# A change to a kernel

A Trainium2 kernel in raw Bass. Each change is traced through the code before it is run; then its result is given, and at the end why.

## The inputs

From the reference program:

~~~python
kernel_name = 'mk_macaron_d2_jaxref_r4_067d3d'
~~~

The reference program's inputs, by name, type and shape:

~~~text
L0_attn_x: float32 [2, 2048, 256]
L0_attn_Wq: float32 [256, 256]
L0_attn_bq: float32 [256]
L0_attn_Wk: float32 [256, 256]
L0_attn_bk: float32 [256]
L0_attn_Wv: float32 [256, 256]
L0_attn_bv: float32 [256]
L0_attn_Wo: float32 [256, 256]
L0_attn_bo: float32 [256]
L0_ffn_gate_weight: float32 [64, 256]
L0_ffn_e_bias: float32 [64]
L0_ffn_w1: float32 [64, 128, 256]
L0_ffn_w2: float32 [64, 256, 128]
L0_ffn_w3: float32 [64, 128, 256]
L0_ffn_shared_gate: float32 [256, 256]
L0_ffn_shared_up: float32 [256, 256]
L0_ffn_shared_down: float32 [256, 256]
L1_attn_Wq1: float32 [256, 256]
L1_attn_Wq2: float32 [256, 256]
L1_attn_Wk1: float32 [256, 256]
L1_attn_Wk2: float32 [256, 256]
L1_attn_Wv: float32 [256, 512]
L1_attn_Wc: float32 [512, 256]
L1_attn_lq1: float32 [16, 16]
L1_attn_lk1: float32 [16, 16]
L1_attn_lq2: float32 [16, 16]
L1_attn_lk2: float32 [16, 16]
L1_ffn_gate_w: float32 [256, 32]
L1_ffn_shared_gate_w: float32 [256, 512]
L1_ffn_shared_up_w: float32 [256, 512]
L1_ffn_shared_down_w: float32 [512, 256]
L1_ffn_routed_gate_w: float32 [32, 256, 512]
L1_ffn_routed_up_w: float32 [32, 256, 512]
L1_ffn_routed_down_w: float32 [32, 512, 256]
~~~

## The kernel

This version passes the check below. Parts that the changes do not touch are left out, as marked.

~~~python
import math
from contextlib import ExitStack
import numpy as np
import concourse.bass as bass
import concourse.mybir as mybir
from concourse.alu_op_type import AluOpType as ALU
ACT = mybir.ActivationFunctionType
AX = mybir.AxisListType
F32 = mybir.dt.float32
F16 = mybir.dt.float16
BF16 = mybir.dt.bfloat16
I32 = mybir.dt.int32
P = 128
B, S, H = 2, 2048, 256
T = B * S
NT = T // P
BLK = 512
# ... lines 18 to 21 left out
NEG_BIG = -3.0e38
# ... lines 23 to 31 left out
NHEAD, DH = 16, 16
SLOPES = [(2.0 ** -0.5) * (2.0 ** -0.5) ** i for i in range(NHEAD)]
LAMBDA_INIT = 0.8 - 0.6 * math.exp(-0.3 * (2 - 1))
def wait_apart(eng, sem, count, *more):
    waits = [(sem, count)] + ([more] if more else [])
    if not isinstance(count, int):
        waits = [(s, eng.to_reg(c)) for s, c in waits]
        eng.wait_ge(sem, 1)
    for s, c in waits:
        eng.wait_ge(s, c)
RING = 8
def rings_of(eng, count, body, ring=RING, start=0):
    i0, i1 = start // ring, count // ring
# ... lines 45 to 50 left out
    for u in range(ring):
        body(count - ring + u, u, i1, None, ring - u)
def after(eng, sem, n, lag, first, count=lambda k: k):
    if first is None or first >= lag:
        eng.wait_ge(sem, count(n - lag + 1))
# ... lines 56 to 58 left out
    def __init__(self, eng, sem, base=0):
        self.eng, self.sem, self.n = eng, sem, base
# ... lines 61 to 87 left out
    def sb(self, name, shape, dt=F32):
        return self.stack.enter_context(self.nc.sbuf_tensor(f"{self.name}_{name}", shape, dt))
    def ps(self, name, shape, dt=F32):
        return self.stack.enter_context(self.nc.psum_tensor(f"{self.name}_{name}", shape, dt))
    def sem(self, name):
        self.sems.append(self.nc.alloc_semaphore(f"{self.name}_{name}"))
        return self.sems[-1]
def norm_phase(nc, name, x, xnT, ident, rows=None, width=0, gate=None, E=0, logits=None):
    with Scope(nc, name) as sc:
# ... lines 97 to 115 left out
        with nc.Block() as block:
# ... lines 117 to 135 left out
            def _(dve):
# ... lines 137 to 143 left out
                c.step(nc.vector.tensor_tensor(mean[:], st[:, :, 1], st[:, :, 4], ALU.add))
                c.step(nc.vector.tensor_tensor(tmp[:], st[:, :, 1], st[:, :, 4], ALU.subtract))
                c.link(nc.vector.tensor_tensor(var[:], st[:, :, 2], st[:, :, 5], ALU.add))
                c.step(nc.vector.tensor_scalar(mean[:], mean[:], 0.5, None, ALU.mult))
                c.link(nc.vector.scalar_tensor_tensor(rstd[:], tmp[:], 0.25, tmp[:], ALU.mult, ALU.mult))
                c.link(nc.vector.scalar_tensor_tensor(tmp[:], var[:], 1.0 / H, rstd[:], ALU.mult, ALU.add))
                nc.vector.tensor_scalar(var[:], tmp[:], EPS, None, ALU.add).then_inc(s_var, 1)
# ... lines 151 to 154 left out
                c.link(nc.vector.scalar_tensor_tensor(rstd[:], tmp[:], 1.5, rstd[:], ALU.add, ALU.mult))
# ... lines 156 to 273 left out
def shared_pool(nc, pool, R, n0, n1):
    def add(n, u, block):
# ... lines 276 to 278 left out
        nc.gpsimd.tensor_tensor(xb, xb, R["sd"][:, u].rearrange("p j h -> p (j h)"),
                                ALU.add).then_inc(R["s_add"], 1)
    def unit(n, u, k, first, last):
# ... lines 282 to 285 left out
        if first != n0:
            add(n - 1, 1 - u, unit_of(R, n - 1, 1 - u, k if u else k - 1)[0])
        if last == 1:
            add(n, u, unit_of(R, n, u, k)[0])
    rings_of(pool, n1, unit, 2, n0)
def shared_res(sc, nh, x, xnT, w_g, w_u, w_d):
# ... lines 292 to 299 left out
    for n in ("g", "u", "silu", "uc", "h", "d", "dc", "add"):
        R["s_" + n] = sc.sem("sh_" + n)
    return R
def positions(nc, dve, c, counts, pos, psP, psC, s_pos, s_posread, E):
    per = BLK // E
    c.link(nc.vector.memset(counts(0), 0.0))
    for r in range(NT // per):
        dve.wait_ge(s_pos, r + 1)
        for j in range(per):
            t = r * per + j
            c.link(nc.vector.tensor_tensor(counts(t + 1), counts(t), psC[:, j * E:(j + 1) * E], ALU.add))
        nc.vector.tensor_tensor(pos[:, r * BLK:(r + 1) * BLK], counts(r * per, per), psP[:],
                                ALU.add).then_inc(s_posread, 1)
# ... lines 313 to 368 left out
def slot_table(nc, dve, c, R, t1, t2, idx, NCOL):
# ... lines 370 to 373 left out
    c.link(nc.vector.scalar_tensor_tensor(t1, raw, float(T // 2), t1, ALU.add, ALU.subtract))
    c.link(nc.vector.scalar_tensor_tensor(t1, t1, R["dummy"][:, 0:1], t2, ALU.subtract, ALU.mult))
    c.link(nc.vector.tensor_scalar(idx, t1, R["dummy"][:, 0:1], None, ALU.add))
def split_slots(nc, c, slot, si, a, pf, cf):
    c.link(nc.vector.tensor_copy(si, slot))
# ... lines 379 to 382 left out
def route0_phase(nc, name, D, C, x, xnT, logits, rows, acc, idx):
    N = NT * E0
    with Scope(nc, name) as sc:
# ... lines 386 to 403 left out
        with nc.Block() as block:
# ... lines 405 to 440 left out
            def _(dve):
# ... lines 442 to 447 left out
                c.link(v.tensor_tensor(te(sfc[:]), te(scv[:]), bias[:].unsqueeze(1).broadcast_to((P, NT, E0)), ALU.add))
# ... lines 449 to 464 left out
                c.link(v.tensor_tensor(gs[:], src[:, 0:n], src[:, n:2 * n], ALU.add))
# ... lines 466 to 472 left out
                c.link(v.tensor_tensor(w1[:], w1[:], w2[:], ALU.add))
                c.link(v.tensor_reduce(te(gm[:], NG0), pair(w1), AX.X, ALU.add))
# ... lines 475 to 480 left out
                for t in range(NT):
                    last = v.match_replace(w2[:, t * E0:(t + 1) * E0], m8[:, t * 8:t * 8 + 8],
                                           w1[:, t * E0:(t + 1) * E0], NEG_BIG)
                c.link(last)
                c.link(v.tensor_scalar(sel[:], w2[:], NEG_BIG, None, ALU.is_le))
                v.tensor_copy(selh[:], sel[:]).then_inc(s_sel, 1)
                c.link(v.tensor_tensor(w1[:], scv[:], sel[:], ALU.mult))
                c.link(v.tensor_reduce(rs[:], te(w1[:]), AX.X, ALU.add))
                c.link(v.tensor_scalar(rs[:], rs[:], 1e-20, None, ALU.add))
# ... lines 490 to 496 left out
                c.link(v.tensor_tensor(te(pos[:]), te(pos[:]), C["ecol1"][:].unsqueeze(1).broadcast_to((P, NT, E0)), ALU.add))
# ... lines 498 to 501 left out
                c.link(v.tensor_scalar(m8[:], m8[:], -1.0, None, ALU.add))
# ... lines 503 to 505 left out
def experts0_phase(nc, name, D, C, x, rows, acc, idx, ident, s_g, s_s, run):
# ... lines 507 to 509 left out
    with Scope(nc, name) as sc:
# ... lines 511 to 521 left out
        s_xt, s_xe, s_h, s_sg, s_hh, s_y, s_yw = (sc.sem(n) for n in ("xt", "xe", "h", "sg", "hh", "y", "yw"))
        s_l = [sc.sem(f"l{q}") for q in range(NQ)]
        with nc.Block() as block:
# ... lines 525 to 538 left out
            def _(pool):
# ... lines 540 to 550 left out
                for n in range(E0):
                    pool.wait_ge(s_yw, n + 1)
                    for a in range(S0):
                        if n or run:
                            pool.wait_ge(s_s[a], s0 + n * 16)
                        nc.gpsimd.indirect_dma_start(
                            out=acc[a], out_offset=column(n, a), in_=y[:, n % RING, a, :], in_offset=None,
                            bounds_check=bound, oob_is_err=True, compute_op=ALU.add).then_inc(s_s[a], 16)
# ... lines 559 to 609 left out
            def _(dve):
# ... lines 611 to 626 left out
                for q in range(NQ):
                    dve.wait_ge(s_l[q], 32)
                    own = slice(q * (NT // NQ) * H, (q + 1) * (NT // NQ) * H)
                    nc.vector.tensor_tensor(x[:, own], x[:, own], x2[:, own], ALU.add)
def route1_phase(nc, name, D, C, x, xnT, logits, rows, eid, idx, dest):
    N = NT * E1
    with Scope(nc, name) as sc:
# ... lines 634 to 639 left out
        top, first, score, slot = (sc.sb(n, [P, NT]) for n in ("top", "first", "score", "slot"))
# ... lines 641 to 650 left out
        with nc.Block() as block:
# ... lines 652 to 677 left out
            def _(dve):
# ... lines 679 to 693 left out
                c.link(v.tensor_scalar(tiles[:], ce[:, N:N + E1], float(P - 1), None, ALU.add))
# ... lines 695 to 698 left out
                c.link(v.tensor_tensor_scan(cum[:], one[:], tiles[:], 0.0, ALU.mult, ALU.add))
                c.link(v.tensor_tensor(base[:], cum[:], tiles[:], ALU.subtract))
                c.link(v.tensor_scalar(base[:], base[:], float(P), None, ALU.mult))
                c.link(v.tensor_tensor(te(w1[:]), te(pos[:]), over_t(base[:]), ALU.add))
                c.link(v.tensor_tensor(w1[:], w1[:], sel[:], ALU.mult))
                c.link(v.tensor_reduce(slot[:], te(w1[:]), AX.X, ALU.add))
                split_slots(nc, c, slot[:], dest[:], (sa[:], sb_[:]), R["pf"][:], R["cf"][:])
# ... lines 706 to 708 left out
                c.link(v.tensor_reduce(w1[:, 0:NS1], cc, AX.X, ALU.add))
# ... lines 710 to 715 left out
def experts1_phase(nc, name, D, C, x, rows, routed, eid, idx, ident, s_g, s_o, run):
    g0, o0 = run * 16 * (NS1 // RING), run * 16 * (NS1 // NY1)
    FC = F1 // P
    with Scope(nc, name) as sc:
# ... lines 720 to 734 left out
        s_gs, s_xt, s_xe, s_gp, s_up, s_sg, s_hh, s_y, s_yc = (
            sc.sem(n) for n in ("gs", "xt", "xe", "gp", "up", "sg", "hh", "y", "yc"))
        quarter = lambda k, u: k * (RING // 4) + (u // 4 + 1 - RING // 4)
        with nc.Block() as block:
# ... lines 739 to 831 left out
            def _(dve):
# ... lines 833 to 847 left out
                for q in range(NQ1):
                    dve.wait_ge(s_r[q], 16)
                    own = slice(q * (NT // NQ1) * H, (q + 1) * (NT // NQ1) * H)
                    nc.vector.scalar_tensor_tensor(x[:, own], r[:, own], 0.5, x[:, own], ALU.mult, ALU.add)
LEVEL_PAIRS = ((0, 0), (0, 1), (0, 2), (1, 0), (1, 1), (2, 0))
KP = len(LEVEL_PAIRS) * DH
QB = S // BLK
KT = S // P
VW = 32
HV = 4
MASKED = -1.0e30
def project_phase(nc, name, D, xnT, mats, wv, vbias, lv, vd, center):
# ... lines 860 to 864 left out
    with Scope(nc, name) as sc:
# ... lines 866 to 883 left out
        def blocks(eng, body):
            for b in range(B):
                if b == 0:
                    for k, (m, half) in enumerate(units):
                        body(k, 0, 0, k, m, half, k)
                with eng.Fori(b == 0, QB) as i:
                    for k, (m, half) in enumerate(units):
                        body((b * QB + i) * nu + k, b, i, k, m, half, None)
        with nc.Block() as block:
            @block.sync
            def _(sp):
                for m, (wm_, b_, _s) in enumerate(mats):
# ... lines 896 to 935 left out
            def _(act):
                act.wait_ge(s_w, 16 * nw)
                if vbias is not None:
                    for m, (_w, _b, scale) in enumerate(mats):
# ... lines 940 to 953 left out
            def _(dve):
# ... lines 955 to 959 left out
                if center:
                    w3 = wv_sb[:].rearrange("p (g v) -> p g v", v=VH)
                    c.link(nc.vector.tensor_reduce(wm[:], w3, AX.X, ALU.add))
# ... lines 963 to 976 left out
                for t in range(NT):
# ... lines 978 to 983 left out
                        nc.vector.tensor_copy(vs[:, u, :, 0:VH - 1], src[:, :, 0:VH - 1]).then_inc(s_vs, 1)
                    else:
                        nc.vector.tensor_tensor(vs[:, u, :, 0:VH], src, vb[:].rearrange("p (h v) -> p h v", h=NHEAD),
                                                ALU.add).then_inc(s_vs, 1)
UNITS = [(Q, kt) for Q in range(QB) for kt in range((Q + 1) * BLK // P)]
LAST_OF = [max(j for j, (q, _) in enumerate(UNITS) if q == Q) for Q in range(QB)]
NU = len(UNITS)
NSLOT = HV * NU
def columns(Q, kt):
    return BLK - P * max(kt - Q * (BLK // P), 0)
def maxima_items():
    out = []
    for t in range(KT):
        n = (t + 1) * P
        for k0 in range(0, n, 2 * BLK):
            m = min(2 * BLK, n - k0)
            out += [(t, k0, m, (h, h + 1)) for h in (0, 2)] if m <= BLK else [(t, k0, m, (h,)) for h in range(HV)]
    return out
ITEMS = maxima_items()
NA = len(ITEMS)
COST = [m * len(heads) for _, _, m, heads in ITEMS]
KINDS = ((0, 8), (8, 4), (12, 4))
KIND_LAST = [max(i for i, it in enumerate(ITEMS) if it[0] == t0 + tc - 1) for t0, tc in KINDS]
NEXT_AT = 19 * HV
_WEIGHT = [columns(*UNITS[n // HV]) + BLK // 2 for n in range(NSLOT)]
_OWN = sum(_WEIGHT[:NEXT_AT]) / sum(_WEIGHT)
CUT = next(i for i in range(NA) if sum(COST[:i]) >= (1 - _OWN) * sum(COST))
M_LATER, K_AT, C_AT = 4, 6, 18
RING_KINDS, NRING = ("A", "M", "C"), 2
def step_order(two_maps, with_prev, with_next):
    at = {}
    put = lambda slot, *e: at.setdefault(slot, []).append(e)
    def spread(d, items, slots):
        total, weights = sum(COST[i] for i in items), sum(_WEIGHT[s] for s in slots)
        where, done, passed = 0, 0, _WEIGHT[slots[0]]
        for i in items:
            while done * weights > passed * total and where < len(slots) - 1:
                where += 1
                passed += _WEIGHT[slots[where]]
            put(slots[where], "A", (d, i))
            done += COST[i]
            if i in KIND_LAST:
                k = KIND_LAST.index(i)
                put(slots[where], "L", (d, k))
                put(slots[where] + M_LATER, "M", (d, k))
    spread(0, range(CUT, NA), range(NEXT_AT))
    if with_next:
        spread(1, range(CUT), range(NEXT_AT, NSLOT))
    if with_prev:
        put(HV * K_AT, "K", 0)
        if two_maps:
            for Q in range(QB):
                put(HV * (C_AT + 2 * Q), "C", Q)
    order = []
    for n in range(NSLOT):
        j, hh = n // HV, n % HV
        order.append(("B", (j, hh)))
        if hh == 2 and (j or with_prev):
            order.append(("V", j - 1))
        order += at.get(n, [])
    return order
FIRST_MAXIMA = [e for i in range(CUT) for e in [("A", (0, i))] + [(k, (0, KIND_LAST.index(i))) for k in "LM" if i in KIND_LAST]]
def attention_phase(nc, name, D, C, lvq, lvk, vd, yT, sums, sgn, maps, qc, kc, F, MR, s_m, st0, s_lk, lk0):
    two = maps == 2
    steps = B * NHEAD * maps // HV
    KB = F + KP
    shared = qc.shape[0] == F
    VCOL = vd.shape[-1] // KT
    YR = P // maps
    nld = 14
    SR = DH if maps == 1 else VW - 1
    SC = HV * S // P
    with Scope(nc, name) as sc:
        qx, kx = (sc.sb(n, [P, 2, HV, S], BF16) for n in ("qx", "kx"))
        vx = sc.sb("vx", [P, 2, KT, VCOL])
        pr = sc.sb("pr", [P, 2, HV, BLK])
        mx = sc.sb("mx", [P, 2, HV, KT])
        r8 = sc.sb("r8", [P, HV, 8])
        ml = [sc.sb(f"ml{k}", [P, HV * 3 * KINDS[0][1]], BF16) for k in range(len(KINDS))]
        mT = sc.sb("mT", [P, len(KINDS), P], BF16)
# ... lines 1064 to 1069 stand in the diff
        s_lq = [sc.sem(f"lq{s}") for s in range(2)]
# ... lines 1071 to 1076 stand in the diff
        NR = uses(step_order(two, True, True))
        NR0 = uses(FIRST_MAXIMA)
        NR1 = uses(step_order(two, False, True))
        NRL = uses(step_order(two, True, False))
        NK = len(KINDS)
        CH = (3, 4, 4)
        def steps_of(eng, body):
            body(0, 0, 0, False, True, NR0)
            before = NR0 + NR1 - NR
            with eng.Fori(0, (steps - 2) // 2) as i:
                body(2 * i + 1, 1, i, True, True, (2 * i + 1) * NR + before)
                body(2 * i + 2, 0, i + 1, True, True, (2 * i + 2) * NR + before)
            for st in range(steps - 1, steps):
                body(st, st % 2, st // 2, True, False, st * NR + before)
        def ring_slots(order, s):
            n, out = 0, {}
            for k, a in order:
                if k in RING_KINDS:
                    out[(k, a)] = ((n + s) % NRING, n)
                    n += 1
            return out
        def released(order, before_order, st):
            num_a, where = {}, []
            for d, o in ((-1, before_order), (0, order)):
                n = 0
                for k, a in o:
                    if k == "A":
                        n += 1
                    if k in RING_KINDS:
                        where.append((d, k, a, n))
            n_before = sum(k == "A" for k, _ in before_order)
            out = {}
            for (d, k, a, n), (_, k2, a2, _) in zip(where, where[NRING:]):
                at = st + d
                if k == "A":
                    value = (s_ar, CUT + st * NA + (n - n_before if d else n))
                elif k == "M":
                    value = (s_mT, (at + a[0]) * NK + a[1] + 1)
                else:
                    value = (s_yn, (at - 1) * QB + a + 1)
                out[(k2, a2)] = value
            own = [w for w in where if w[0] == 0]
            return {(k, a): out[(k, a)] for _, k, a, _ in own if (k, a) in out}
        def exp_slot(n, s):
            return (n + s) % 3
        with nc.Block() as block:
            @block.sync
            def _(sp):
                def load_queries(st, s):
                    for g in range(2):
                        if two:
                            lq, r0, own = lvq[g], st * (2 * DH), slice(g, HV, 2)
                        else:
                            lq, r0, own = lvq[0], st * (HV * DH) + g * 2 * DH, slice(2 * g, 2 * g + 2)
                        at = F
                        for n in (3, 2, 1):
                            for h, hh in enumerate(range(HV)[own]):
                                sp.dma_start(qx[at:at + n * DH, s, hh, :],
                                             lq[3 - n, ds(r0 + h * DH, DH), :].unsqueeze(0).broadcast_to((n, DH, S))
                                             ).then_inc(s_lq[s], 16)
                            at += n * DH
                        sp.dma_start(qx[0:F, s, own, :], qc.unsqueeze(1).broadcast_to((F, 2, S)) if shared else
                                     qc[ds((st * HV + 2 * g) * F, 2 * F), :].rearrange("(h f) s -> f h s", h=2)
                                     ).then_inc(s_lq[s], 16)
                    sp.dma_start(vx[:, s].rearrange("p k c -> p (k c)"),
                                 vd[ds(st, 1)].rearrange("g p c -> p (g c)")).then_inc(s_v[s], 16)
                def sums_out(st, s, use):
                    sp.wait_ge(s_oev, (st + 1) * QB)
                    sp.dma_start(sums[s, 0].rearrange("(r q) -> r q", q=S), osb[SR:P:VW, s, :]).then_inc(s_sd[s], 16)
                    sp.wait_ge(s_sd[s], 16 * (use + 1))
                    sp.dma_start(sm[:, s, :], sums[s, 0].rearrange("(p c) -> p c", c=SC)).then_inc(s_sm[s], 16)
                def inverses_in(st, s, use):
                    sp.wait_ge(s_rc, st + 1)
                    sp.dma_start(sums[s, 1].rearrange("(p c) -> p c", c=SC), sm[:, s, :]).then_inc(s_rd[s], 16)
                    if not two and not (isinstance(use, int) and use == 0):
                        sp.wait_ge(s_yo[s], 16 * use)
                    sp.wait_ge(s_rd[s], 16 * (use + 1))
                    for r in range(HV):
                        sp.dma_start(rec[r * VW:(r + 1) * VW, s, :],
                                     sums[s, 1][r * S:(r + 1) * S].partition_broadcast(VW)).then_inc(s_rec[s], 16)
                def result_out(st, s, Q):
                    if two:
                        sp.wait_ge(s_yn, st * QB + Q + 1)
                        sp.dma_start(yT[ds(st * YR, YR), Q * BLK:(Q + 1) * BLK], yo[0:YR, Q % 2, :]).then_inc(s_yo[Q % 2], 16)
                    elif Q == 0:
                        sp.wait_ge(s_z, st + 1)
                        sp.dma_start(yT[ds(st * YR, YR), :], rec[:, s, :]).then_inc(s_yo[s], 16)
                def body(st, s, use, prev, nxt, before):
                    if prev:
                        sums_out(st - 1, 1 - s, use + s - 1)
                    if nxt:
                        if prev:
                            sp.wait_ge(s_av, st * NU)
                        load_queries(st + 1, 1 - s)
                    if prev:
                        inverses_in(st - 1, 1 - s, use + s - 1)
                    if prev:
                        for Q in range(QB):
                            result_out(st - 1, 1 - s, Q)
                load_queries(0, 0)
                steps_of(sp, body)
                end, s = steps - 1, (steps - 1) % 2
                sums_out(end, s, end // 2)
                inverses_in(end, s, end // 2)
                for Q in range(QB):
                    result_out(end, s, Q)
                for u in range(2):
                    sp.wait_ge(s_yo[u], 16 * (steps * QB // 2 if two else steps // 2))
            @block.gpsimd
            def _(pool):
                def store_maxima(st, s, k):
                    t0, tc = KINDS[k]
                    pool.wait_ge(s_mT, st * NK + k + 1)
                    for hh in range(HV):
                        pool.dma_start(qx[MR:MR + 3, s, hh, t0 * P:(t0 + tc) * P].rearrange("l (t q) -> l t q", q=P),
                                       mT[hh * 3 * tc:(hh + 1) * 3 * tc, k, :]).then_inc(s_m[k], 16)
                def load_keys(st, s):
                    at = {3: F, 2: F + 3 * DH, 1: F + 5 * DH}
                    for g in range(2):
                        if two:
                            lk, r0, own = lvk[g], st * (2 * DH), slice(g, HV, 2)
                        else:
                            lk, r0, own = lvk[0], st * (HV * DH) + g * 2 * DH, slice(2 * g, 2 * g + 2)
                        for n in (2, 1, 3):
                            for h, hh in enumerate(range(HV)[own]):
                                pool.dma_start(kx[at[n]:at[n] + n * DH, s, hh, :],
                                               lk[0:n, r0 + h * DH:r0 + (h + 1) * DH, :]).then_inc(s_lk[s], 16)
                        pool.dma_start(kx[0:F, s, own, :], kc.unsqueeze(1).broadcast_to((F, 2, S)) if shared else
                                       kc[(st * HV + 2 * g) * F:(st * HV + 2 * g + 2) * F, :].rearrange("(h f) s -> f h s", h=2)
                                       ).then_inc(s_lk[s], 16)
                def scaled(st, s, use):
                    pool.wait_ge(s_rec[s], 16 * HV * (use + 1))
                    nc.gpsimd.tensor_tensor(rec[:, s, :], osb[:, s, :], rec[:, s, :], ALU.mult).then_inc(s_z, 1)
                def body(st, s, use, prev, nxt, before):
                    if nxt:
                        if prev:
                            pool.wait_ge(s_av, st * NU)
                        load_keys(st + 1, 1 - s)
                    store_maxima(st, s, 1)
                    if prev:
                        scaled(st - 1, 1 - s, use + s - 1)
                    store_maxima(st, s, 2)
                    if nxt:
                        store_maxima(st + 1, 1 - s, 0)
                load_keys(0, 0)
                store_maxima(0, 0, 0)
                for st in range(steps):
                    body(st, st % 2, st // 2, st > 0, st < steps - 1, None)
                scaled(steps - 1, (steps - 1) % 2, (steps - 1) // 2)
            @block.tensor
            def _(pe):
                def maxima(i, s, slot):
                    t, k0, m, heads = ITEMS[i]
# ... lines 1230 to 1241 stand in the diff
                    nc.tensor.transpose(psA[0:ml[k].shape[1], slot, 0:P // 2].bitcast(BF16), ml[k][:],
                                        C["identb"]).then_inc(s_af, 1)
                def scores(j, hh, st, s, first):
                    Q, kt = UNITS[j]
                    n = HV * j + hh
                    if hh == 0 and kt == 0 and Q != 1:
                        pe.wait_ge(s_m[max(Q - 1, 0)], 16 * HV * (st0 + st + 1))
                    if n >= 3:
                        pe.wait_ge(s_exp, st * NSLOT + n - 2)
                    elif not first:
                        pe.wait_ge(s_exp, st * NSLOT - {0: (1, 0, 0), 1: (2, 1, 0)}[s][n])
                    r = kt - Q * (BLK // P)
                    off = P * max(r, 0)
                    slot = exp_slot(n, s)
                    last = nc.tensor.matmul(psB[:, slot, off:BLK], kx[0:KB, s, hh, kt * P:(kt + 1) * P],
                                            qx[0:KB, s, hh, Q * BLK + off:(Q + 1) * BLK], start=True, stop=r < 0)
                    if r >= 0:
                        last = nc.tensor.matmul(psB[:, slot, off:off + P], C["identb"], C["maskB"],
                                                start=False, stop=True)
                    last.then_inc(s_b, 1)
                def values(j, st, s):
                    Q, kt = UNITS[j]
                    off = P * max(kt - Q * (BLK // P), 0)
                    pe.wait_ge(s_exp, st * NSLOT + HV * (j + 1))
                    if kt == 0 and not (Q == 0 and isinstance(st, int) and st == 0):
                        pe.wait_ge(s_oev, st * QB + Q)
                    for hh in range(HV):
                        vcol = (hh // maps) * VW
                        last = nc.tensor.matmul(psO[hh * VW:(hh + 1) * VW, off:BLK],
                                                vx[:, s, kt, vcol:vcol + VW], pr[:, j % 2, hh, off:BLK],
                                                start=(kt == 0), stop=(kt == (Q + 1) * (BLK // P) - 1))
                    last.then_inc(s_av, 1)
                def difference(Q, st, s, slot):
                    pe.wait_ge(s_z, st)
                    nc.tensor.matmul(psA[0:YR, slot, 0:BLK], C["merge"], rec[:, 1 - s, Q * BLK:(Q + 1) * BLK],
                                     start=True, stop=True).then_inc(s_af, 1)
                pe.wait_ge(s_lq[0], 16 * nld)
                pe.wait_ge(s_lk[0], 16 * (lk0 + nld))
                n = 0
                for k, (d, a) in FIRST_MAXIMA:
                    if k in RING_KINDS:
                        if n >= NRING:
                            p = n - NRING
                            if p == KIND_LAST[0] + 1:
                                pe.wait_ge(s_mT, 1)
                            else:
                                pe.wait_ge(s_ar, p + 1 if p <= KIND_LAST[0] else p)
                        slot = (n - NR0) % NRING
                        n += 1
                    if k == "A":
                        maxima(a, 0, slot)
                    elif k == "M":
                        levels(0, a, 0, 0, slot)
                def body(st, s, use, prev, nxt, before):
                    order = step_order(two, prev, nxt)
                    earlier = FIRST_MAXIMA if not prev else step_order(two, not isinstance(st, int), True)
                    slots, freed = ring_slots(order, s), released(order, earlier, st)
                    pe.wait_ge(s_v[s], 16 * (use + 1))
                    arrived = False
                    for k, a in order:
                        if k in RING_KINDS:
                            slot = slots[(k, a)][0]
                            pe.wait_ge(*freed[(k, a)])
                        if k == "A":
                            d, i = a
                            if d and not arrived:
                                arrived = True
                                pe.wait_ge(s_lq[1 - s], 16 * nld * (use + s + 1))
                                pe.wait_ge(s_lk[1 - s], 16 * nld * (use + s + 1) + 16 * lk0)
                            maxima(i, 1 - s if d else s, slot)
                        elif k == "M":
                            levels(*a, st, s, slot)
                        elif k == "C":
                            difference(a, st, s, slot)
                        elif k == "B":
                            scores(*a, st, s, not prev)
                        elif k == "V" and a < 0:
                            values(NU - 1, st - 1, 1 - s)
                        elif k == "V":
                            values(a, st, s)
                steps_of(pe, body)
                values(NU - 1, steps - 1, (steps - 1) % 2)
                if two:
                    for Q in range(QB):
                        pe.wait_ge(s_ar, steps * NA)
                        pe.wait_ge(s_mT, steps * NK)
                        pe.wait_ge(s_yn, (steps - 1) * QB + max(Q - NRING + 1, 0))
                        difference(Q, steps, steps % 2, (Q + NRL + 1) % NRING)
            @block.scalar
            def _(act):
                def evict(Q, st, s):
                    act.wait_ge(s_av, st * NU + LAST_OF[Q] + 1)
                    if Q == 0 and not (isinstance(st, int) and st < 2):
                        act.wait_ge(s_z, st - 1)
                    nc.scalar.copy(osb[:, s, Q * BLK:(Q + 1) * BLK], psO[:]).then_inc(s_oev, 1)
                def body(st, s, use, prev, nxt, before):
                    for j, (Q, kt) in enumerate(UNITS):
                        off = P * max(kt - Q * (BLK // P), 0)
                        if prev or j >= 2:
                            act.wait_ge(s_av, st * NU + j - 1)
                        for hh in range(HV):
                            n = HV * j + hh
                            act.wait_ge(s_b, st * NSLOT + n + 1)
                            nc.scalar.activation(pr[:, j % 2, hh, off:BLK], psB[:, exp_slot(n, s), off:BLK],
                                                 ACT.Exp).then_inc(s_exp, 1)
                        if j == 0 and prev:
                            evict(QB - 1, st - 1, 1 - s)
                        if j - 1 in LAST_OF[:-1]:
                            evict(LAST_OF.index(j - 1), st, s)
                steps_of(act, body)
                evict(QB - 1, steps - 1, (steps - 1) % 2)
            @block.vector
            def _(dve):
# ... lines 1355 to 1360 stand in the diff
                    v.tensor_reduce(out, src, AX.X, ALU.max).then_inc(s_ar, 1)
                def levels(d, k, st, reduced):
                    t0, tc = KINDS[k]
                    at, m, r = st + d, mx[:, 0, :, t0:t0 + tc], r8[:, :, 0:tc]
                    lv = ml[k][:, 0:HV * 3 * tc].rearrange("p (h l t) -> p h l t", h=HV, l=3)
                    c = Chain(dve, s_c, at * sum(CH) + sum(CH[:k]))
                    dve.wait_ge(s_ar, reduced)
                    if k:
                        c.link(v.tensor_tensor(m, m, mx[:, 1, :, t0:t0 + tc], ALU.max))
                    c.link(v.tensor_scalar(lv[:, :, 0, :], m, -1.0, None, ALU.mult))
                    c.link(v.scalar_tensor_tensor(r, m, -1.0, lv[:, :, 0, :], ALU.mult, ALU.subtract))
                    c.link(v.tensor_copy(lv[:, :, 1, :], r))
                    v.tensor_tensor(lv[:, :, 2, :], r, lv[:, :, 1, :], ALU.subtract).then_inc(s_L, 1)
                def transposed(d, k, st, slot, count):
                    n = HV * 3 * KINDS[k][1]
                    dve.wait_ge(s_af, count)
                    if d or st0 or not (isinstance(st, int) and st == 0):
                        dve.wait_ge(s_m[k], 16 * HV * (st0 + st + d))
                    v.tensor_copy(mT[0:n, k, :], psA[0:n, slot, 0:P // 2].bitcast(BF16)).then_inc(s_mT, 1)
                def inverses(st, s, use):
                    last = sm[:, 1 - s, :]
                    dve.wait_ge(s_sm[1 - s], 16 * (use + s))
                    v.reciprocal(last, last).then_inc(s_k if two else s_rc, 1)
                    if two:
                        dve.wait_ge(s_k, st)
                        v.tensor_scalar(last, last, sgn[:, ds(st - 1, 1)], None, ALU.mult).then_inc(s_rc, 1)
                def difference(Q, st, slot, count):
                    dve.wait_ge(s_af, count)
# ... lines 1389 to 1394 stand in the diff
                for k, (d, a) in FIRST_MAXIMA:
                    slot = (n - NR0) % NRING
                    if k == "A":
                        n += 1
                        maximum(a, slot, n)
                    elif k == "L":
                        levels(0, a, 0, n)
                    elif k == "M":
                        n += 1
                        transposed(0, a, 0, slot, n)
                def body(st, s, use, prev, nxt, before):
                    order = step_order(two, prev, nxt)
                    slots = ring_slots(order, s)
                    reduced = 0
                    for k, a in order:
                        if k in RING_KINDS:
                            slot, n = slots[(k, a)]
                        if k == "A":
                            reduced += 1
                            maximum(a[1], slot, before + n + 1)
                        elif k == "L":
                            levels(*a, st, CUT + st * NA + reduced)
                        elif k == "M":
                            transposed(*a, st, slot, before + n + 1)
                        elif k == "K":
                            inverses(st, s, use)
                        elif k == "C":
                            difference(a, st, slot, before + n + 1)
                steps_of(dve, body)
                inverses(steps, steps % 2, steps // 2)
                if two:
                    last = NR0 + NR1 + (steps - 2) * NR + NRL
                    for Q in range(QB):
                        difference(Q, steps, (Q + NRL + 1) % NRING, last + Q + 1)
def output_phase(nc, name, D, C, x, yT, wo, scale, norm):
    NCH = NHEAD * VW // P
    NY = 4
    NO = 1 if norm else 2
    with Scope(nc, name) as sc:
        w = sc.sb("w", [P, NCH, H])
        y = sc.sb("y", [P, NY, NCH, BLK])
        psO = sc.ps("psO", [P, NO, TPB, H])
        s_w, s_mm, s_x, s_yn = (sc.sem(n) for n in ("w", "mm", "x", "yn"))
        s_y = [sc.sem(f"y{u}") for u in range(NY)]
        if norm:
            sq = sc.sb("sq", [P, 2, NCH, BLK])
            sd = sc.sb("sd", [NHEAD, 2, BLK])
            eps = sc.sb("eps", [P, 1])
            psN = sc.ps("psN", [NHEAD, 2, BLK])
            psE = sc.ps("psE", [P, NCH, BLK])
            s_e, s_sq, s_nm, s_sd, s_rc, s_ex = (sc.sem(n) for n in ("e", "sq", "nm", "sd", "rc", "ex"))
        def blocks(eng, body):
            for b in range(B):
                for i in range(QB):
                    body(b * QB + i, b, i * BLK, i % NY, b * QB // NY + i // NY + 1)
        with nc.Block() as block:
            @block.sync
            def _(sp):
                sp.dma_start(w[:], wo).then_inc(s_w, 16)
                def load(n, b, q, u, k):
                    after(sp, s_mm, n, NY, n)
                    src = yT[b * NCH * P:(b + 1) * NCH * P, q:q + BLK]
                    sp.dma_start(y[:, u], src.rearrange("(c p) s -> p c s", p=P)).then_inc(s_y[u], 16)
                blocks(sp, load)
            @block.scalar
            def _(act):
                def square(n, u, k):
                    act.wait_ge(s_y[u], 16 * k)
                    after(act, s_nm, n, 2, n)
                    nc.scalar.activation(sq[:, n % 2], y[:, u], ACT.Square).then_inc(s_sq, 1)
                def body(n, b, q, u, k):
                    if n < NB - 1:
                        square(n + 1, (n + 1) % NY, (n + 1) // NY + 1)
                    act.wait_ge(s_nm, n + 1)
                    after(act, s_ex, n, 2, n)
                    nc.scalar.activation(sd[:, n % 2], psN[:, n % 2], ACT.Sqrt, bias=eps[0:NHEAD, 0:1]).then_inc(s_sd, 1)
                if norm:
                    act.wait_ge(s_e, 1)
                    square(0, 0, 1)
                    blocks(act, body)
            @block.vector
            def _(dve):
                def add(n, b, q):
                    dve.wait_ge(s_mm, n + 1)
                    at = (b * KT + q // P) * H
                    xb = x[:, at:at + TPB * H]
                    nc.vector.scalar_tensor_tensor(xb, psO[:, n % NO].rearrange("p j h -> p (j h)"), scale, xb,
                                                   ALU.mult, ALU.add).then_inc(s_x, 1)
# ... lines 1483 to 1485 left out
                def body(n, b, q, u, k):
                    if norm:
# ... lines 1488 to 1491 left out
                        if n:
                            add(n - 1, (n - 1) // QB, (n - 1) % QB * BLK)
                    if not norm or n == NB - 1:
                        add(n, b, q)
# ... lines 1496 to 1537 left out
def lambda_phase(nc, name, D, C, sgn):
    steps = sgn.shape[-1]
    with Scope(nc, name) as sc:
# ... lines 1541 to 1544 left out
        with nc.Block() as block:
# ... lines 1546 to 1553 left out
            def _(dve):
# ... lines 1555 to 1557 left out
                c.link(nc.vector.tensor_reduce(s[:], m[:].rearrange("p k (s d) -> p (k s) d", d=DH), AX.X, ALU.add))
                dve.wait_ge(s_e, 1)
                c.link(nc.vector.tensor_tensor(m[:, 0, 0:steps], s[:, 0:steps], s[:, steps:], ALU.subtract))
                c.link(nc.vector.tensor_scalar(m[:, 0, 0:steps], m[:, 0, 0:steps], LAMBDA_INIT, None, ALU.add))
                nc.vector.tensor_scalar(sgn, m[:, 0, 0:steps], C["lam_mul"], C["lam_add"], ALU.mult, ALU.add)
# ... lines 1563 to 1574 left out
BF16_CONSTS = (("tri", P), ("ones", P), ("identb", P), ("maskA", P), ("maskB", P))
def constants():
    p = np.arange(P)
    row = lambda a: np.tile(np.asarray(a)[None, :], (P, 1))
# ... lines 1579 to 1597 left out
    h = dict(tri=later, ones=np.ones((P, P)), identb=np.eye(P), maskA=np.where(later, MASKED, 0.0),
# ... lines 1599 to 1602 left out
    for st in range(steps):
        for hh in range(HV):
            for l, s in enumerate(three_levels(np.float32(SLOPES[st % (NHEAD // HV) * HV + hh]))):
                r = 3 * l if l == 0 else 3 * l + 3
                q[st, hh, r], k[st, hh, r] = -(j // BLK) * BLK, s
                q[st, hh, r + 1], k[st, hh, r + 1] = s, j // P * P
                q[st, hh, r + 2], k[st, hh, r + 2] = s, j % P
            k[st, hh, BIAS_MAX:BIAS_MAX + 3] = 1
# ... lines 1611 to 1616 left out
def constants_phase(nc, sc, si, D, x):
# ... lines 1618 to 1626 left out
    C = {"iota_h": h[:]}
    for buf, names in ((f, F32_CONSTS), (b, BF16_CONSTS)):
        at = 0
        for n, w in names:
            C[n] = buf[:, at:at + w]
            at += w
# ... lines 1633 to 1700 left out
def lay_out(I):
# ... lines 1702 to 1724 left out
    heads = (np.arange(P) // (2 * VW))[:, None] + 2 * (np.arange(B * NHEAD // 2) % (NHEAD // 2))[None, :]
    D["L1_lam"] = np.stack([I["L1_attn_" + n][heads].reshape(P, -1) for n in ("lq1", "lq2", "lk1", "lk2")], 1)
# ... lines 1727 to 1740 left out
~~~

## The check

Each version is built for the chip and then run in the instruction-level simulator with its race detector on. The run must end, and the outputs must be finite and agree with the reference within bounds. A version can fail by a data race, a semaphore race, a deadlock, NaN or inf, wrong values, a read of memory that it has not written, or a refusal by the build. The simulator fills memory that was never written with NaN and refuses most reads of bytes that still belong to an earlier tile.

## Change 1, to the kernel above

~~~diff
--- before.py
+++ after.py
@@ -1064,6 +1064,7 @@
         osb, rec = (sc.sb(n, [P, 2, S]) for n in ("osb", "rec"))
         sm = sc.sb("sm", [P, 2, SC])
         yo = sc.sb("yo", [P, 2, BLK])
+        mask = sc.sb("mask", [P, 2 * BLK])
         psB = sc.ps("psB", [P, 3, BLK])
         psA = sc.ps("psA", [P, NRING, 2 * BLK])
         psO = sc.ps("psO", [P, BLK])
@@ -1071,6 +1072,7 @@
         s_v = [sc.sem(f"v{s}") for s in range(2)]
         s_yo = [sc.sem(f"yo{s}") for s in range(2)]
         s_sd, s_sm, s_rd, s_rec = ([sc.sem(f"{n}{s}") for s in range(2)] for n in ("sd", "sm", "rd", "rec"))
+        s_mk = sc.sem("mk")
         s_b, s_exp, s_av, s_oev, s_af, s_ar, s_c, s_L, s_mT, s_k, s_rc, s_z, s_yn = (
             sc.sem(n) for n in ("b", "exp", "av", "oev", "afull", "aread", "chain", "L", "mT", "k", "rc", "z", "yn"))
         uses = lambda order: sum(k in RING_KINDS for k, _ in order)
@@ -1230,12 +1232,8 @@
                     runs = [(hh, b * BLK, k0, m) for b, hh in enumerate(heads)] if len(heads) == 2 else \
                         [(heads[0], 0, k0, BLK), (heads[0], BLK, k0 + BLK, m - BLK)]
                     for hh, at, k, n in runs:
-                        diag = k + n == (t + 1) * P
                         last = nc.tensor.matmul(psA[:, slot, at:at + n], qx[0:KB, s, hh, t * P:(t + 1) * P],
-                                                kx[0:KB, s, hh, k:k + n], start=True, stop=not diag)
-                        if diag:
-                            last = nc.tensor.matmul(psA[:, slot, at + n - P:at + n], C["identb"], C["maskA"],
-                                                    start=False, stop=True)
+                                                kx[0:KB, s, hh, k:k + n], start=True, stop=True)
                     last.then_inc(s_af, 1)
                 def levels(d, k, st, s, slot):
                     pe.wait_ge(s_L, (st + d) * NK + k + 1)
@@ -1355,6 +1353,15 @@
                 v = nc.vector
                 def maximum(i, slot, count):
                     t, k0, m, heads = ITEMS[i]
+                    if k0 + m == (t + 1) * P:
+                        wait_apart(dve, s_af, count)
+                        dve.wait_ge(s_mk, 1)
+                        for b, hh in enumerate(heads):
+                            last = v.tensor_tensor_reduce(psA[:, slot, b * BLK:b * BLK + m], psA[:, slot, b * BLK:b * BLK + m],
+                                                          mask[:, 2 * BLK - m:2 * BLK], 1.0, NEG_BIG, ALU.add, ALU.max,
+                                                          mx[:, k0 // (2 * BLK), hh, t:t + 1])
+                        last.then_inc(s_ar, 1)
+                        return
                     dve.wait_ge(s_af, count)
                     out = mx[:, k0 // (2 * BLK), heads[0]:heads[-1] + 1, t]
                     src = psA[:, slot, :].rearrange("p (h k) -> p h k", h=2)[:, :, 0:m] if len(heads) == 2 else psA[:, slot, 0:m]
@@ -1389,6 +1396,8 @@
                     if not (isinstance(st, int) and (st - 1) * (QB // 2) + Q // 2 == 0):
                         dve.wait_ge(s_yo[Q % 2], ((st - 1) * (QB // 2) + Q // 2) * 16)
                     v.tensor_copy(yo[0:YR, Q % 2, :], psA[0:YR, slot, 0:BLK]).then_inc(s_yn, 1)
+                v.memset(mask[:, 0:2 * BLK - P], 0.0)
+                v.tensor_copy(mask[:, 2 * BLK - P:2 * BLK], C["maskA"]).then_inc(s_mk, 1)
                 for k in range(1, NK):
                     v.memset(ml[k][:], 0.0)
                 n = 0
~~~

### Trace

1. The hunks in order.
- SBUF tile `mask` `[P, 1024]` fp32 is added to the attention scope.
- Semaphore `s_mk` is added.
- PE `maxima`: the second matmul (`identb` × `maskA`) into `psA` is removed, and every run now has `stop=True`.
- DVE `maximum`: an item ending at the diagonal now runs one `tensor_tensor_reduce` per head. It writes `psA` in place and writes an `mx` column. `s_ar` rises once, on the last one.
- DVE preamble: a memset of `mask[:, 0:896]`, then a copy of `C["maskA"]` into `mask[:, 896:1024]` with `s_mk` +1.

2. Space for `mask`: 4096 B per partition. The phase holds `qx`+`kx` 65536, `vx` at most about 16384 (HV·VW = 128 columns, assuming `VCOL` is that), `pr` 16384, `mx` 512, `r8` 128, `ml` 576, `mT` 768, `osb`+`rec` 32768, `sm` 512 and `yo` 4096. That is 137664, and 141760 with `mask`. `x` at 32·256·4 = 32768 gives 174528 if resident. The Trainium skill gives about 208 KiB usable, i.e. 212992. The lines that place the other resident buffers are left out, so the total cannot be formed exactly, but about 37 KiB remains for them. PSUM is unchanged: `psB` 3 banks, `psA` 2·4096 B = 4 banks, `psO` 1, making 8.

3. Do the masked items on DVE match those PE used to mask? PE tested `k + n == (t + 1) * P` per run; DVE tests `k0 + m == (t + 1) * P` per item.
- t=0: m=128, heads (0,1), runs at 0 and 512, both diagonal. DVE: 0+128=128, true.
- t=5: n=768, one head, runs (0, 512) and (512, 256). Only the second was diagonal, since 512+256=768. DVE: true for the item.
- t=8: chunk k0=0, m=1024 against 1152 is false, and neither run was diagonal. Chunk k0=1024, m=128 is true.
- t=15: k0=1024, m=1024 gives 2048, true; the first chunk is false.
The sets agree.

4. Which columns are masked? The slice `mask[:, 2 * BLK - m:2 * BLK]` has width m, with the last 128 columns equal to `maskA` and the rest zero.
- m=128: columns 896:1024, all `maskA`.
- m=768: 256:1024, so psA columns 640:768 are masked. The old code used `at + n - P` = 512+256-128 = 640, the same.
- m=1024: 0:1024, masked at 896:1024.
For two heads the source starts at `b * BLK`, and m ≤ 512 stays inside each bank. Orientation: the removed matmul gave `identb.T @ maskA`, which is `maskA[q, k]` unchanged; the addition applies the same matrix by partition q. The copy converts bf16 to fp32 exactly, so the added value is the same -1e30 as rounded in bf16.

5. Is every byte of the DVE source written? Two-head items write `at:at+m` for at=0 and 512. One-head items write 0:512 and 512:m, with m>512. Each matmul has `start=True`, so it overwrites whatever DVE left in place. The Trainium skill says VectorE writes do not touch the has_written bits, and `first_mm` clears them, so the in-place -1e30 values cannot leak into the next user of the slot. Later users are another `maxima`, a transpose that overwrites, or `difference` with `start=True`.

6. Does `stop=True` matter on each run? Each run is now a complete one-matmul group in its own bank. `last.then_inc(s_af, 1)` is now on the second run's matmul, still one per item. The skill says matmuls complete in program order, so this count covers both.

7. Operand legality. `psA` is the only PSUM tensor input and `mask` is in SBUF, so the limit of one PSUM input holds. The output to PSUM is fp32, a 4-byte dtype. An m=1024 item spans two banks of one slot; the former `tensor_reduce` also read `psA[:, slot, 0:m]`, and the one-bank limit is stated for a matmul. The output equals the first input element for element, so there is no shifted overlap, and a PSUM operand excludes the two-port mode. Both SBUF and PSUM operands start at partition 0. The accumulator target `mx[:, c, hh, t:t+1]` is `[P, 1]` in SBUF. The argument order of `tensor_tensor_reduce` is not shown by any other printed call; read as scale 1.0, initial NEG_BIG, op add, reduce max, it is consistent. This stays a small residue.

8. Does `mx` get the same layout? The old output was `mx[:, k0 // (2 * BLK), heads..., t]`. The new one writes the same index per head: t=9 heads (2,3), k0=1024 goes to `mx[:, 1, 2, 9]` and `mx[:, 1, 3, 9]`. `levels` with k=1 takes the max of halves 0 and 1, both written. For k=0 only half 0 is read. The start value -3e38 lies below any real maximum, as each row keeps an unmasked score if `maskA` spares the diagonal, which is the same matrix as before.

9. Can `s_ar` fire before the first head is finished? For two-head items the first op carries no increment. PE then reuses the slot on `pe.wait_ge(*freed[...])`, and `levels` reads `mx` after `dve.wait_ge(s_ar, reduced)`. The question is whether the second op's completion covers the first. The skill calls the VectorE queue strict FIFO, while warning that the DRAIN after an op is no visibility fence for a reader without a semaphore. Here the readers do wait on the later op's completion. The printed `match_replace` loop links only its `last` and then reads all of `w2`, resting on the same property. The two ops touch disjoint banks and disjoint `mx` columns, so neither reads the other's result. This closes for order of completion.

10. Counts of `s_ar`. One per item either way, so NA per step and CUT in the prologue are intact: `CUT + st * NA + n` in `released` still equals what DVE posts. `s_af` counts are unchanged too, as the removed matmul never carried an additional increment.

11. The waits. `wait_apart(dve, s_af, count)` with an integer count (prologue) is one `wait_ge`. With a loop expression it makes a register, waits for 1, then waits for the count. `s_af` only rises during the phase, so the extra wait for 1 is weaker and cannot block. How many registers the repeated `to_reg` holds cannot be told from the text: 48 diagonal items per step, two steps per loop body. The former `dve.wait_ge(s_af, count)` took the same expression, and the explicit register use is the less certain part.

12. Who writes `mask` before the first read? The memset and copy are issued before the `FIRST_MAXIMA` loop, and each diagonal item does `dve.wait_ge(s_mk, 1)`. The copy's completion follows the memset's on the FIFO, so both parts are covered. `C["maskA"]` is one of `BF16_CONSTS`, filled by the constants phase. PE does not wait on `s_mk`, so no cycle arises: the increment depends on nothing. It has one increment and a wait for 1, so no other increment can meet it.

13. PSUM collisions and reuse. DVE now writes `psA[slot]` between the `s_af` wait and `s_ar`. ACT touches only `psB` and `psO`. PE is held from that slot until `s_ar` and meanwhile writes the other slot, in other banks. `mx` rewrites in the next step follow the `c.link`ed reads in `levels` on the same engine.

14. Weighing. Masks, columns, counts and banks agree. The riskiest new access is the in-place write of `psA` by the first head's unsignalled op, closed by `last.then_inc(s_ar, 1)` on the in-order engine. What remains is the builder's acceptance of the new instruction form and of the added registers, neither contradicted by a printed line. The forecast is a pass.

Verdict before the run: it passes the check (chance of passing: 75 in 100).

### Result

The version passed the check. It also gave the right result on a Trainium2 chip.

## Why change 1 passed

A near version failed with a data race:

~~~text
RaceCondition: Single-core race (core 0)
WRITE(ba_junk) without proper synchronization with prior op WRITE(ba_junk) which is DVE instruction #733, but this WRITE is only synchronized with DVE instructions through #730.
Prior Instruction I-11400 : DVE TENSOR_TENSOR_REDUCE_ADD_MAX wait:S[ba_mk]>=1 out=[dt.bfloat16@ba_junk_set:[[1024, 128], [1, 128]], dt.float32@ba_mx_set:[[128, 128], [1, 1]]] in=[dt.float32@ba_psA_set:[[2048, 128], [1, 128]], dt.float32@ba_mask_set+896:[[1024, 128], [1, 128]], -300000000000000000000000000000000000000, 1] isa_opcode=174 verify=True op_name=TENSOR_TENSOR_REDUCE_ADD_MAX rd1_en=True subdim=0 shape=CustomDveShape.TTSS imm2=0.0 row=1 perf_max=0 stateful=False 
[cut]
~~~

From that version to this one:

~~~diff
--- before.py
+++ after.py
@@ -1065,5 +1065,5 @@
         sm = sc.sb("sm", [P, 2, SC])
         yo = sc.sb("yo", [P, 2, BLK])
-        mask, junk = sc.sb("mask", [P, 2 * BLK]), sc.sb("junk", [P, 2 * BLK], BF16)
+        mask = sc.sb("mask", [P, 2 * BLK])
         psB = sc.ps("psB", [P, 3, BLK])
         psA = sc.ps("psA", [P, NRING, 2 * BLK])
@@ -1358,5 +1358,5 @@
                         dve.wait_ge(s_mk, 1)
                         for b, hh in enumerate(heads):
-                            last = v.tensor_tensor_reduce(junk[:, 0:m], psA[:, slot, b * BLK:b * BLK + m],
+                            last = v.tensor_tensor_reduce(psA[:, slot, b * BLK:b * BLK + m], psA[:, slot, b * BLK:b * BLK + m],
                                                           mask[:, 2 * BLK - m:2 * BLK], 1.0, NEG_BIG, ALU.add, ALU.max,
                                                           mx[:, k0 // (2 * BLK), hh, t:t + 1])
~~~

The change was most exposed at the elementwise output of `tensor_tensor_reduce`. Only `mx` is wanted, yet every call also writes `m` elementwise columns.

In the near version both heads of an item wrote `junk[:, 0:m]`, and nothing between the calls makes DVE wait on itself. The message gives WRITE(ba_junk) after WRITE(ba_junk). The prior op, #733, is a 128-column call at `ba_psA` offset 0, and the later write is synchronized only through #730. The later instruction is not printed; it is likely the second head's call.

In this version the output is `psA[:, slot, b * BLK:b * BLK + m]`. The two heads write columns from 0 and from 512, each with m ≤ 512, so they never overlap. The next write to the same slot is ordered by a round trip: `last.then_inc(s_ar, 1)`, then PE's `pe.wait_ge(*freed[(k, a)])`, PE's matmuls with `last.then_inc(s_af, 1)`, then `wait_apart(dve, s_af, count)`. The `mx` columns differ by `hh`.

The deciding rule comes from the message: two DVE writes to the same bytes need proper synchronization between them, a wait or an explicit drain, even on one engine. The skill page warns that DRAIN does not make a same-engine read-after-write safe. It does not describe write-after-write. Nothing printed reads `junk`, so harm on a chip from the near version is not shown (not run).

The trace in hindsight. The forecast was right. Step 9 decided it, with "The two ops touch disjoint banks and disjoint `mx` columns", together with step 13, "PE is held from that slot until `s_ar`". These are the two facts that `junk` lacked: separate bytes within an item, and a semaphore path between items.

The recount agrees: 137664 and 141760 bytes, 8 PSUM banks, 48 diagonal items per step, and old mask column 640 for t=5.

Step 2 rested on left-out buffers and an assumed `VCOL`. Step 7 guessed the argument order, and step 11 left the register count open. The pass settles that the build accepts the form, the registers and the space; the correct values settle the argument order.

To carry over. When a reduction on DVE is given an elementwise output that nobody needs, check whether consecutive calls write the same bytes. Either the ranges must be disjoint, or a semaphore path (as the slot's `s_ar`/`s_af` round trip gives here) or an explicit drain must lie between the writes.
